# A change to a kernel

A Trainium2 kernel in raw Bass. Each change is traced through the code before it is run; then its result is given, and at the end why.

## The inputs

From the reference program:

~~~python
kernel_name = 'mk_prb_d2_jaxref_r8_3534d8'
~~~

The reference program's inputs, by name, type and shape:

~~~text
L0_attn_inputs: float32 [8, 1024, 128]
L0_attn_key_param_tokens: float32 [512, 128]
L0_attn_value_param_tokens: float32 [512, 128]
L0_ffn_norm_scale: float32 [128]
L0_ffn_wg: float32 [128, 16]
L0_ffn_bg: float32 [16]
L0_ffn_w1: float32 [16, 128, 256]
L0_ffn_b1: float32 [16, 256]
L0_ffn_w2: float32 [16, 128, 128]
L0_ffn_b2: float32 [16, 128]
L1_attn_Wq: float32 [128, 128]
L1_attn_Wk: float32 [128, 128]
L1_attn_Wv: float32 [128, 128]
L1_attn_Wb: float32 [128, 4]
L1_attn_conv_q_w: float32 [128, 1, 4]
L1_attn_conv_k_w: float32 [128, 1, 4]
L1_attn_conv_v_w: float32 [128, 1, 4]
L1_attn_rms_w: float32 [32]
L1_attn_Wo: float32 [128, 128]
L1_ffn_w_gate: float32 [352, 128]
L1_ffn_w_up: float32 [352, 128]
L1_ffn_w_down: float32 [128, 352]
~~~

## The kernel

This version passes the check below. Parts that the changes do not touch are left out, as marked.

~~~python
import math
from contextlib import ExitStack
import numpy as np
import concourse.bass as bass
from concourse import mybir
F32 = mybir.dt.float32
F32R = mybir.dt.float32r
BF16 = mybir.dt.bfloat16
I32 = mybir.dt.int32
ALU = mybir.AluOpType
ACT = mybir.ActivationFunctionType
AX = mybir.AxisListType.X
P = 128
BATCH, SEQ, DIM = 8, 1024, 128
TOKENS = BATCH * SEQ
TILE = 512
SUBS = TILE // P
TILES = TOKENS // TILE
NSUB = TOKENS // P
PARAMS = 512
PC = PARAMS // P
EXPERTS, TOPK = 16, 4
# ... lines 23 to 25 left out
HEADS, HD = 4, 32
TAPS = 4
CH = 32
# ... lines 29 to 31 left out
GROUP = 128
GROUPS = SEQ // GROUP
NCH = BATCH * GROUP // CH
# ... lines 35 to 40 left out
        self.eng, self.sem, self.base, self.n = eng, sem, base, 0
    def step(self, ins):
        self.n += 1
        ins.then_inc(self.sem, 1)
        self.eng.wait_ge(self.sem, self.base + self.n)
def wait_free(eng, sem, t, per_tile, depth=2):
    if isinstance(t, int) and t < depth:
        return
    eng.wait_ge(sem, (t - (depth - 1)) * per_tile)
def wait_landed(eng, sems, t, u, per_tile):
    eng.wait_ge(sems[u], (t // 2 + 1) * per_tile)
def wait_sent(eng, sems, t, u, per_tile):
    if isinstance(t, int) and t < 2:
        return
    eng.wait_ge(sems[u], (t // 2) * per_tile)
def wait_before_product(pe, passed, sem, value):
    pe.wait_ge(sem, value)
    pe.sem_inc(passed, 1)
def sweep(eng, tiles, stages, straight_steps=0):
    most = max(lag for lag, _ in stages)
    first = max(most + 2 + (most % 2), straight_steps)
# ... lines 62 to 78 left out
    chain.step(eng.tensor_reduce(scale, v(x), AX, ALU.max, apply_absolute_value=True))
# ... lines 80 to 90 left out
    chain.step(eng.tensor_reduce(scale, v(x), AX, ALU.max, apply_absolute_value=True))
# ... lines 92 to 102 left out
def two_blocks_kernel(nc, x, key, value, norm_scale, wg, bg, w1, b1, w2, b2,
                      Wq, Wk, Wv, Wb, conv_q, conv_k, conv_v, rms_w, Wo, w_gate, w_up, w_down, out):
    with ExitStack() as ctx:
        def keep(name, shape, dt=F32):
            return ctx.enter_context(nc.sbuf_tensor(name, shape, dt))
        def scratch(name, shape, dt=F32):
            return nc.dram_tensor(name, shape, dt, kind="Internal").ap()
        w = dict(
            setup_sems=[],
# ... lines 112 to 125 stand in the diff
            wgu=keep("wgu", [P, 2, FFN]),
            wd=keep("wds", [P, 3, DIM]),
            st=keep("st", [P, NSUB, 6]),
            mean=keep("mean", [P, NSUB]),
            rs=keep("rs", [P, NSUB]),
            rr=keep("rr", [P, NSUB]),
            upper=keep("upper", [P, 2, CH]),
        )
# ... lines 134 to 143 stand in the diff
        with ExitStack() as front:
            def hold(name, shape, dt=F32):
                return front.enter_context(nc.sbuf_tensor(name, shape, dt))
            f = dict(
                xmT=hold("xmT", [P, TOKENS]),
                gate=kept["gate"],
            )
            with nc.sbuf_tensor("xsT", [P, TOKENS], F32) as xsT, \
                    nc.sbuf_tensor("logits", [P, NSUB, EXPERTS], F32) as logits, \
                    nc.sbuf_tensor("top", [P, NSUB, 8], F32) as top:
                f.update(xsT=xsT, logits=logits, top=top)
# ... lines 155 to 160 stand in the diff
def setup_pass(nc, w, x, key, value, norm_scale, wg, bg, w1, b1, w2, b2,
               Wq, Wk, Wv, Wb, conv_q, conv_k, conv_v, rms_w, Wo, w_gate, w_up, w_down):
    with ExitStack() as ctx:
        def sb(name, shape, dt=F32):
            return ctx.enter_context(nc.sbuf_tensor(name, shape, dt))
        def sem(name):
            w["setup_sems"].append(ctx.enter_context(nc.semaphore(name)))
            return w["setup_sems"][-1]
        key_rows = sb("key_rows", [P, PC, DIM])
# ... lines 170 to 188 left out
        ps = [ctx.enter_context(nc.psum_tensor(f"setup_ps{i}", [P, 512], F32)) for i in range(7)]
        loaded, act_loaded = sem("setup_loaded"), sem("setup_act_loaded")
# ... lines 191 to 293 left out
                    dve.tensor_scalar(w["w1"][:, :, s, :], w1_split[:, :, s, :], scale_col[:, 0:1], None,
                                      ALU.mult).then_inc(chain_sem, 1)
                    chain.n += 1
                dve.tensor_scalar(w["gram_wg"][:, DIM:], wg_raw[:, :], scale_col[:, 0:1], None,
                                  ALU.mult).then_inc(chain_sem, 1)
# ... lines 299 to 306 left out
                dve.tensor_copy(w["keyT"][:, :], ps[0][:, :]).then_inc(taken, 1)
                dve.wait_ge(turned, 5)
                dve.tensor_copy(w["gram_wg"][:, 0:DIM], ps[1][:, 0:DIM]).then_inc(taken, 1)
                dve.wait_ge(turned, 6)
                dve.tensor_copy(w["b1"][:, 0, :], ps[2][:, 0:EXPERTS]).then_inc(taken, 1)
                dve.tensor_scalar(w["b1"][:, 1, :], ps[2][:, EXPERTS:2 * EXPERTS], 1.0, None,
                                  ALU.add).then_inc(taken, 1)
# ... lines 314 to 350 left out
    chain.step(dve.scalar_tensor_tensor(out=diff[:, :], in0=diff[:, :], scalar=0.25, in1=diff[:, :], op0=ALU.mult,
                                        op1=ALU.mult))
    chain.step(dve.tensor_tensor(tmp[:, :], m2e, m2o, ALU.add))
    chain.step(dve.scalar_tensor_tensor(out=var[:, :], in0=tmp[:, :], scalar=1.0 / DIM, in1=diff[:, :],
                                        op0=ALU.mult, op1=ALU.add))
def turn_pass(nc, w, f):
    with ExitStack() as ctx:
        def sb(name, shape, dt=F32):
            return ctx.enter_context(nc.sbuf_tensor(name, shape, dt))
        def sem(name):
            return ctx.enter_context(nc.semaphore(name))
# ... lines 362 to 372 left out
        tr = [ctx.enter_context(nc.psum_tensor(f"turn_m{i}", [P, TILE], F32)) for i in range(2)]
# ... lines 374 to 481 left out
        def sb(name, shape, dt=F32):
            return ctx.enter_context(nc.sbuf_tensor(name, shape, dt))
        def sem(name):
            return ctx.enter_context(nc.semaphore(name))
# ... lines 486 to 493 left out
        ps_g = [ctx.enter_context(nc.psum_tensor(f"tok_g{i}", [EXPERTS, TILE], F32)) for i in range(2)]
# ... lines 495 to 594 left out
def experts_pass(nc, w, f):
    with ExitStack() as ctx:
        def sb(name, shape, dt=F32):
            return ctx.enter_context(nc.sbuf_tensor(name, shape, dt))
        def sem(name):
            return ctx.enter_context(nc.semaphore(name))
# ... lines 601 to 621 left out
        E = EXPERTS
# ... lines 623 to 642 left out
                def step(t, parity, e, more):
                    n, cols = t * E + e, bass.ds(TILE * t, TILE)
                    if e == 0:
                        wait_free(sp, biased, t, 1)
                        sp.dma_start(gates[parity][:, :], f["gate"][:, cols]).then_inc(gates_loaded[parity], 16)
                    if before(t, e, 4):
                        sp.wait_ge(weighted, n - 3)
                    sp.dma_start(gate_row[e % 4][:, :], f["gate"][e:e + 1, cols].to_broadcast([P, TILE]))\
                      .then_inc(row_loaded[e % 4], 16)
# ... lines 652 to 687 left out
                def step(t, parity, e, more):
                    up(t, parity, e)
                    if before(t, e, 3):
                        tile, expert = before(t, e, 3)
                        down_proj(tile, parity if e >= 3 else 1 - parity, expert)
                    if e == 6 and not (isinstance(t, int) and t == 0):
                        turn_y(t - 1, 1 - parity)
                    if e == 9:
                        bias(t, parity)
# ... lines 697 to 748 left out
                def multiply(t, e):
                    u, n = e % 2, t * E + e
                    dve.wait_ge(a_glu, n + 1)
                    dve.wait_ge(b_cut, n + 1)
                    a = glu_a[e % 4][:, :]
                    dve.scalar_tensor_tensor(a, a, GLU_LIMIT, b_raw[u][:, :], ALU.min, ALU.mult)\
                       .then_inc(multiplied, 1)
# ... lines 756 to 767 left out
                    dve.tensor_tensor(w1_lo[:, e, :, :], w["w1"][:, e, :, :], w1_hi[:, e, :, :], ALU.subtract)\
# ... lines 769 to 781 left out
                def step(t, parity, e, more):
                    if isinstance(t, int) and t == 0 and e + 2 < E:
                        split(e + 2)
                    if e == 10 and not (isinstance(t, int) and t == 0):
                        count(t - 1)
                    if e == 11 and more:
                        split_tile(t + 1, 1 - parity)
                    if before(t, e, 1):
                        cut_b(*before(t, e, 1))
                    if before(t, e, 2):
                        weigh(*before(t, e, 2))
                    if before(t, e, 1):
                        multiply(*before(t, e, 1))
                    if e == 8 and not (isinstance(t, int) and t == 0):
                        add(t - 1, 1 - parity)
# ... lines 797 to 808 left out
def project_pass(nc, w, kept):
    with ExitStack() as ctx:
        def sb(name, shape, dt=F32):
            return ctx.enter_context(nc.sbuf_tensor(name, shape, dt))
        def sem(name):
            return ctx.enter_context(nc.semaphore(name))
# ... lines 815 to 826 left out
        conv_hi, conv_lo = sb("conv_hi", [P, 3, TAPS, DIM], F32R), sb("conv_lo", [P, 3, TAPS, DIM], F32R)
        wb_hi, wb_lo = sb("wb_hi", [P, HEADS, HD], F32R), sb("wb_lo", [P, HEADS, HD], F32R)
        weights_hi, weights_lo, nT_lo_ready = sem("weights_hi"), sem("weights_lo"), sem("nT_lo_ready")
# ... lines 830 to 836 stand in the diff
        kq_out = [sb(f"kq_out{i}", [P, 2, TILE]) for i in range(2)]
        v_out = [sb(f"v_out{i}", [P, TILE]) for i in range(2)]
        ps_n = ctx.enter_context(nc.psum_tensor("prj_n", [P, TILE], F32))
        ps_q = ctx.enter_context(nc.psum_tensor("prj_q", [P, TILE], F32))
        ps_k = [ctx.enter_context(nc.psum_tensor(f"prj_{i}", [P, TILE], F32)) for i in range(4)]
        chain_sem, to_root, rooted_all = sem("prj_chain"), sem("prj_to_root"), sem("prj_rooted")
        quant_chain, round_chain, head_chain = sem("quant_chain"), sem("round_chain"), sem("head_chain")
# ... lines 844 to 847 left out
        squared, to_square, n2_ready, rooted = sem("squared"), sem("to_square"), sem("n2_ready"), sem("n_rooted")
        out_ready, stored = sem("prj_out_ready"), [sem(f"prj_stored{i}") for i in range(2)]
# ... lines 850 to 852 left out
        def _(block):
# ... lines 854 to 859 left out
            def _(dve):
# ... lines 861 to 908 left out
                def gate(k):
                    def stage(t, u):
                        if k == 0:
                            wait_free(dve, out_ready, t, 3)
                        dve.wait_ge(squashed, 4 * t + k + 1)
                        dve.tensor_tensor(silu[k][u][:, :], ps_k[k][:, :], sig[k][u][:, :], ALU.mult)\
# ... lines 915 to 927 stand in the diff
                    def stage(t, u):
                        dve.wait_ge(squared, 2 * t + k + 1)
                        dve.tensor_reduce(n2[:, NT * k:NT * k + NT], sq[k][:, :].rearrange("p (n d) -> p n d", d=HD),
                                          AX, ALU.add).then_inc(head_chain, 1)
                    return stage
                def heads_scale(t, u):
                    dve.wait_ge(head_chain, 6 * t + 2)
                    dve.tensor_scalar(n2[:, 0:NT], n2[:, 0:NT], float(HD), None, ALU.mult).then_inc(n2_ready, 1)
                def heads_invert(t, u):
                    dve.wait_ge(rooted, t + 1)
                    dve.reciprocal(inv[:, :], root[:, :]).then_inc(head_chain, 1)
# ... lines 939 to 952 stand in the diff
                def lower_n(t, u):
                    dve.wait_ge(nT_ready, t + 1)
                    wait_free(dve, convolved, t, 4)
                    dve.tensor_tensor(nT_lo[u][:, HIST:], ps_n[:, :], nT_hi[u][:, HIST:], ALU.subtract)\
                       .then_inc(nT_lo_ready, 1)
                sweep(dve, TILES, [(2, heads_turn), (0, quant_max), (2, heads_sum(0)),
# ... lines 959 to 962 left out
            def _(act):
                for part in (nT_hi[0], nT_lo[0]):
                    act.activation(part[:, 0:HIST], w["ident"][:, 0:HIST], ACT.Copy, scale=0.0).then_inc(no_past, 1)
                for whole, hi in ((w["conv"], conv_hi), (w["wb"], wb_hi)):
                    act.activation(hi[:], whole[:], ACT.Copy).then_inc(weights_hi, 1)
                act.wait_ge(to_root, 1)
                act.activation(diff[:, :], tmp[:, :], ACT.Sqrt).then_inc(rooted_all, 1)
                def normalise(t, u):
                    wait_free(act, n_turned, t, 1)
                    wait_free(act, xq_scaled, t, 1)
                    for j in range(SUBS):
                        at = bass.ds(SUBS * t + j, 1)
# ... lines 975 to 983 stand in the diff
                        act.wait_ge(xq_ready, t)
                    act.activation(q_size[:, :], xq[u][:, :, :].rearrange("p c d -> p (c d)"), ACT.Abs)\
# ... lines 986 to 992 left out
                def keep_n(t, u):
                    act.wait_ge(n_turned, t + 1)
                    wait_free(act, convolved, t, 4)
                    act.activation(nT_hi[u][:, HIST:], ps_n[:, :], ACT.Copy).then_inc(nT_ready, 1)
# ... lines 997 to 1019 left out
            def _(pe):
# ... lines 1021 to 1038 left out
                def convolve(t, u, which):
# ... lines 1040 to 1044 left out
                    for k in which:
# ... lines 1046 to 1050 left out
                        mm.then_inc(convolved, 1)
# ... lines 1052 to 1058 left out
                sweep(pe, TILES, [(1, lambda t, u: convolve(t, u, (0,))), (0, turn), (1, lambda t, u: convolve(t, u, (1, 2))), (1, betas), (0, turn_q)])
            @block.sync
            def _(sp):
                def store_q(t, u):
                    sp.wait_ge(qT_ready, t + 1)
                    sp.dma_start(kept["xq"][:, bass.ds(TILE * t, TILE)], qT[u][:, :]).then_inc(q_stored[u], 16)
                def store(t, u):
                    sp.wait_ge(out_ready, 3 * t + 3)
# ... lines 1067 to 1077 stand in the diff
            return ctx.enter_context(nc.sbuf_tensor(name, shape, dt))
        def sem(name):
            return ctx.enter_context(nc.semaphore(name))
        def ps(name, shape):
            return ctx.enter_context(nc.psum_tensor(name, shape, F32))
# ... lines 1083 to 1096 stand in the diff
        rT = [sb(f"rT{h}", [P, HB, CH]) for h in range(2)]
        r = [sb(f"r{h}", [P, HB, CH]) for h in range(2)]
        mid = [sb(f"mid{h}", [P, HB, HD]) for h in range(2)]
# ... lines 1100 to 1159 stand in the diff
            def _(pool):
                fill = Chain(pool, eye_filled, 0)
                fill.step(pool.memset(eye[:, :, :], 0.0))
                fill.step(pool.affine_select(out=eye[:, :, :], in_=eye[:, :, :], compare_op=ALU.not_equal, fill=1.0,
                                             base=0, pattern=[[1, CH], [-1, CH]], channel_multiplier=0))
                for h in range(2):
                    pool.memset(S[h][:, :, :], 0.0).then_inc(zeroed, 1)
# ... lines 1167 to 1189 stand in the diff
                                wait_before_product(pe, passed, o_copied, at[h] - 1)
# ... lines 1191 to 1197 stand in the diff
                        if c == 0:
                            pe.wait_ge(t_ready, g + 1)
                        for h in range(2):
                            wait_before_product(pe, passed, r_ready, at[h] + 1)
# ... lines 1202 to 1208 stand in the diff
                            wait_before_product(pe, passed, mid_ready, at[h] + 1)
# ... lines 1210 to 1303 stand in the diff
                                  rT[h][:, :, :].rearrange("p b c -> p (b c)")).then_inc(r_ready, 1)
# ... lines 1305 to 1311 stand in the diff
                    dve.tensor_tensor(S[h][:, :, :], S[h][:, :, :], ps_s[h][:, :, 64:96], ALU.add)\
                       .then_inc(s_added, 1)
# ... lines 1314 to 1344 stand in the diff
            return ctx.enter_context(nc.sbuf_tensor(name, shape, dt))
        def sem(name):
            return ctx.enter_context(nc.semaphore(name))
        def ps(name, shape):
            return ctx.enter_context(nc.psum_tensor(name, shape, F32))
        NT = TILE // CH
# ... lines 1351 to 1353 left out
        rows, sq = sb("o_rows", [P, TILE]), sb("o_sq", [P, TILE])
# ... lines 1355 to 1369 left out
        turned, squared, m2_ready, rooted = sem("o_turned"), sem("o_squared"), sem("m2_ready"), sem("o_rooted")
# ... lines 1371 to 1374 left out
        down, final, stored = sem("ffn_down"), sem("final"), [sem(f"fin_stored{i}") for i in range(2)]
# ... lines 1376 to 1571 left out
~~~

## The check

Each version is built for the chip and then run in the instruction-level simulator with its race detector on. The run must end, and the outputs must be finite and agree with the reference within bounds. A version can fail by a data race, a semaphore race, a deadlock, NaN or inf, wrong values, a read of memory that it has not written, or a refusal by the build. The simulator fills memory that was never written with NaN and refuses most reads of bytes that still belong to an earlier tile. The race detector takes semaphore waits and drains, with what follows from them, as order. Queue order serves between TensorE's matmuls and transposes, except in the row-tile case below; on another engine it does not order a compute instruction's write after an earlier compute instruction's read, whatever the distance. It also counts as data races, when nothing orders them, two engines on one PSUM bank and 32-partition quadrant, reads included; two matmuls from different row tiles of one tiling mode into one bank and quadrant; and two Pool instructions in which different Q7 cores both read or both write the same 16 partitions, the cores being counted from each operand's start partition. A wait on an engine's compute instruction covers its earlier compute instructions. Most reads of SBUF or PSUM bytes last written under another tensor's name are refused, padding included.

## Change 1, to the kernel above

~~~diff
--- before.py
+++ after.py
@@ -112,14 +112,6 @@
             acc=keep("acc", [P, NSUB, DIM]),
             ident=keep("ident", [P, P]),
             ident16=keep("ident16", [P, P], BF16),
-            keyT=keep("keyT", [P, PARAMS]),
-            value=keep("value", [P, PC, DIM]),
-            gram_wg=keep("gram_wg", [P, DIM + EXPERTS]),
-            bg=keep("bg_rows", [P, EXPERTS]),
-            w1=keep("w1s", [P, EXPERTS, 2, DIM]),
-            w2=keep("w2s", [P, EXPERTS, DIM]),
-            b1=keep("b1s", [P, 2, EXPERTS]),
-            b2=keep("b2s", [EXPERTS, DIM]),
             conv=keep("convs", [P, 3, TAPS, DIM]),
             wb=keep("wbs", [P, HEADS, HD]),
             wo=keep("wos", [P, DIM]),
@@ -134,10 +126,24 @@
         kept = dict(
             kq=scratch("kq_scratch", [P, 2, TOKENS]),
             k=scratch("k_scratch", [P, TOKENS]),
+            kr=scratch("k_rows_scratch", [P, TOKENS]),
             v=scratch("v_scratch", [P, TOKENS]),
             xq=scratch("xq_scratch", [P, TOKENS]),
             o=scratch("o_scratch", [P, TOKENS]),
             gate=scratch("gate_scratch", [EXPERTS, TOKENS]),
+        )
+        early = ctx.enter_context(ExitStack())
+        def first(name, shape, dt=F32):
+            return early.enter_context(nc.sbuf_tensor(name, shape, dt))
+        w.update(
+            keyT=first("keyT", [P, PARAMS]),
+            value=first("value", [P, PC, DIM]),
+            gram_wg=first("gram_wg", [P, DIM + EXPERTS]),
+            bg=first("bg_rows", [P, EXPERTS]),
+            w1=first("w1s", [P, EXPERTS, 2, DIM]),
+            w2=first("w2s", [P, EXPERTS, DIM]),
+            b1=first("b1s", [P, 2, EXPERTS]),
+            b2=first("b2s", [EXPERTS, DIM]),
         )
         setup_pass(nc, w, x, key, value, norm_scale, wg, bg, w1, b1, w2, b2,
                    Wq, Wk, Wv, Wb, conv_q, conv_k, conv_v, rms_w, Wo, w_gate, w_up, w_down)
@@ -155,6 +161,7 @@
                 turn_pass(nc, w, f)
                 tokens_pass(nc, w, f)
             experts_pass(nc, w, f)
+        early.close()
         project_pass(nc, w, kept)
         delta_pass(nc, w, kept)
         finish_pass(nc, w, kept, out)
@@ -830,7 +837,8 @@
         qT = [sb(f"qT{i}", [P, TILE]) for i in range(2)]
         sig = [[sb(f"sig{k}_{i}", [P, TILE]) for i in range(2)] for k in range(4)]
         silu = [[sb(f"silu{k}_{i}", [P, TILE]) for i in range(2)] for k in range(3)]
-        rows = [sb(f"rows{k}", [P, TILE]) for k in range(2)]
+        q_rows = sb("q_rows", [P, TILE])
+        k_rows = [sb(f"k_rows{i}", [P, TILE]) for i in range(2)]
         sq = [sb(f"sq{k}", [P, TILE]) for k in range(2)]
         n2, root, inv = sb("n2", [P, 2 * NT]), sb("root_n", [P, 2 * NT]), sb("inv_n", [P, 2 * NT])
         k_out = [sb(f"k_out{i}", [P, TILE]) for i in range(2)]
@@ -915,13 +923,13 @@
                            .then_inc(freed, 1)
                     return stage
                 def heads_turn(t, u):
-                    wait_sent(dve, stored, t, u, 48)
+                    wait_sent(dve, stored, t, u, 64)
                     dve.wait_ge(freed, 3 * t + 3)
                     dve.wait_ge(squashed, 4 * t + 4)
                     if not (isinstance(t, int) and t == 0):
                         dve.wait_ge(out_ready, 3 * t)
-                    for k in range(2):
-                        dve.transpose(rows[k][:, :], silu[k][u][:, :]).then_inc(to_square, 1)
+                    for k, rows in enumerate((q_rows, k_rows[u])):
+                        dve.transpose(rows[:, :], silu[k][u][:, :]).then_inc(to_square, 1)
                     dve.tensor_tensor(v_out[u][:, :], silu[2][u][:, :], sig[3][u][:, :], ALU.mult)\
                        .then_inc(out_ready, 1)
                 def heads_sum(k):
@@ -939,14 +947,14 @@
                 def heads_divide(k):
                     def stage(t, u):
                         dve.wait_ge(head_chain, 6 * t + 3)
-                        r = rows[k][:, :].rearrange("p (n d) -> p n d", d=HD)
+                        r = (q_rows, k_rows[u])[k][:, :].rearrange("p (n d) -> p n d", d=HD)
                         dve.tensor_tensor(r, r, inv[:, NT * k:NT * k + NT].unsqueeze(2).to_broadcast([P, NT, HD]),
                                           ALU.mult).then_inc(head_chain, 1)
                     return stage
                 def heads_back(t, u):
                     dve.wait_ge(head_chain, 6 * t + 5)
-                    dve.transpose(k_out[u][:, :], rows[1][:, :]).then_inc(head_chain, 1)
-                    dve.transpose(kq_out[u][:, 1, :], rows[0][:, :]).then_inc(out_ready, 1)
+                    dve.transpose(k_out[u][:, :], k_rows[u][:, :]).then_inc(head_chain, 1)
+                    dve.transpose(kq_out[u][:, 1, :], q_rows[:, :]).then_inc(out_ready, 1)
                     dve.wait_ge(head_chain, 6 * t + 6)
                     dve.tensor_tensor(kq_out[u][:, 0, :], k_out[u][:, :], sig[3][u][:, :], ALU.mult)\
                        .then_inc(out_ready, 1)
@@ -975,9 +983,9 @@
                         act.activation(xn[u][:, j, :], acc[:, at, :].rearrange("p a d -> p (a d)"), ACT.Identity,
                                        scale=rs[:, at], bias=shift[:, at]).then_inc(xn_ready, 1)
                 def square(t, u):
-                    for k in range(2):
+                    for k, rows in enumerate((q_rows, k_rows[u])):
                         act.wait_ge(to_square, 2 * t + k + 1)
-                        act.activation(sq[k][:, :], rows[k][:, :], ACT.Square).then_inc(squared, 1)
+                        act.activation(sq[k][:, :], rows[:, :], ACT.Square).then_inc(squared, 1)
                 def size(t, u):
                     act.wait_ge(xq_scaled, t + 1)
                     if not (isinstance(t, int) and t == 0):
@@ -1067,11 +1075,12 @@
                     cols = bass.ds(TILE * t, TILE)
                     sp.dma_start(kept["v"][:, cols], v_out[u][:, :]).then_inc(stored[u], 16)
                     sp.dma_start(kept["k"][:, cols], k_out[u][:, :]).then_inc(stored[u], 16)
+                    sp.dma_start(kept["kr"][:, cols], k_rows[u][:, :]).then_inc(stored[u], 16)
                     sp.dma_start(kept["kq"][:, :, cols], kq_out[u][:, :, :]).then_inc(stored[u], 16)
                 sweep(sp, TILES, [(0, store_q), (2, store)])
                 for u in range(2):
                     sp.wait_ge(q_stored[u], 16 * TILES // 2)
-                    sp.wait_ge(stored[u], 48 * TILES // 2)
+                    sp.wait_ge(stored[u], 64 * TILES // 2)
 def delta_pass(nc, w, kept):
     with ExitStack() as ctx:
         def sb(name, shape, dt=F32):
@@ -1083,14 +1092,14 @@
         CG = GROUP // CH
         HB = BATCH // 2
         k_in = [sb(f"k_in{i}", [P, NCH, CH]) for i in range(2)]
-        kq_in = [sb(f"kq_in{i}", [P, 2, NCH, CH]) for i in range(2)]
+        kq_in = [sb(f"kq_in{i}", [P, 2, NCH, CH]) for i in range(4)]
         v_in = [sb(f"v_in{i}", [P, NCH, CH]) for i in range(2)]
-        lt = sb("lt", [P, NCH, CH])
-        lower = sb("lower", [P, CH, CH])
-        tinv = sb("tinv", [P, CH, CH])
-        prod = sb("solve_prod", [P, 2, CH, CH])
+        lt = sb("lt", [P, CH, NCH])
+        lower = [sb(f"lower{i}", [P, CH, CH]) for i in range(2)]
+        tinv = [sb(f"tinv{i}", [P, CH, CH]) for i in range(2)]
+        prod = [sb(f"solve_prod{i}", [P, CH, CH]) for i in range(2)]
         tt = [sb(f"tt{i}", [P, NCH, CH]) for i in range(2)]
-        ak = [sb(f"ak{i}", [P, 2, NCH, CH]) for i in range(2)]
+        ak = [sb(f"ak{i}", [P, 2, NCH, CH]) for i in range(4)]
         o_buf = [sb(f"o_buf{i}", [P, NCH, CH]) for i in range(2)]
         S = [sb(f"S{h}", [P, HB, HD]) for h in range(2)]
         ST = [sb(f"ST{h}", [P, HB, HD]) for h in range(2)]
@@ -1100,60 +1109,68 @@
         ps_g = [ps(f"dl_g{i}", [P, 8, 2, CH]) for i in range(2)]
         ps_s = [ps(f"dl_s{h}", [P, HB, 128]) for h in range(2)]
         ps_m = [ps(f"dl_m{h}", [P, HB, CH]) for h in range(2)]
-        loaded, grammed, gram_taken = [sem(f"dl_loaded{i}") for i in range(2)], sem("grammed"), sem("gram_taken")
-        k_turned, l_turned, eyed, solve = sem("k_turned"), sem("l_turned"), sem("eyed"), sem("solve")
+        k_loaded, v_loaded = [sem(f"dl_k_loaded{i}") for i in range(2)], [sem(f"dl_v_loaded{i}") for i in range(2)]
+        grammed, gram_taken, lt_copied = sem("grammed"), sem("gram_taken"), sem("lt_copied")
+        l_turned, eyed, solve = sem("l_turned"), sem("eyed"), [sem(f"solve{i}") for i in range(2)]
         t_ready, zeroed, passed = sem("t_ready"), sem("dl_zeroed"), sem("dl_passed")
         read_s, rt_ready, r_ready = sem("read_s"), sem("rt_ready"), sem("r_ready")
         mid_done, mid_ready, out_done = sem("mid_done"), sem("mid_ready"), sem("out_done")
         s_added, st_ready, o_copied, o_stored = sem("s_added"), sem("st_ready"), sem("o_copied"), [sem(f"o_stored{i}") for i in range(2)]
         eye, eye_filled = sb("eye", [P, CH, CH]), sem("eye_filled")
         STEPS = 2 * CG
-        GRAM_PLACES = {0: (0, 1, 2, 3)}
-        def pieces(j):
-            n = CH - 1 - j
-            return [(j + 1, CH)] if n * (j + 1) < SPLIT_FROM else [(j + 1, j + 1 + n // 2), (j + 1 + n // 2, CH)]
-        SPLIT_FROM = 120
-        SOLVED = [2 * sum(len(pieces(i)) for i in range(j)) for j in range(CH)]
-        SOLVE = SOLVED[CH - 1]
-        def share_out(first):
-            weight = [(1, 4, 1, 1)[k % 4] for k in range(2 * first, 4 * CG)]
-            cost = [60 * len(pieces(j)) + (CH - 1 - j) * (j + 1) for j in range(CH - 1)]
-            shares, j = [], 0
-            for k in range(len(weight)):
-                until = sum(cost) * sum(weight[:k + 1]) / sum(weight)
-                start = j
-                while j < CH - 1 and sum(cost[:j + 1]) <= until + 0.5 * cost[j]:
-                    j += 1
-                shares.append(range(start, CH - 1 if k == len(weight) - 1 else j))
-            return shares
+        QUARTERS = 4
+        HALF = 15
+        ALONE = 6
+        SOLVE = 2 * (CH - 1)
+        GRAM_PLACES = {0: (0, 1), 1: (2, 3)}
         def heads():
             return [slice(HD * h, HD * h + HD) for h in range(HEADS)]
         def cols(ap, g):
-            return ap.rearrange("p (b g t) -> p b g t", b=BATCH, g=GROUPS)[:, :, bass.ds(g, 1), :]\
+            return ap.rearrange("p (b g t) -> p b g t", b=BATCH, g=GROUPS)[:, :, g:g + 1, :]\
                      .rearrange("p b a t -> p b (a t)")
-        def program(eng, step):
-            for s in range(4):
-                step(s, s % 2, True, s > 0)
-            with eng.Fori(2, GROUPS // 2) as i:
-                for u in range(2):
-                    step(2 * i + u, u, True, True)
-            step(GROUPS, 0, False, True)
+        def share_out(costs):
+            weight = [(1, 4, 1, 1)[k % 4] for k in range(4 * CG)]
+            shares, j = [], 0
+            for k in range(len(weight)):
+                until = sum(costs) * sum(weight[:k + 1]) / sum(weight)
+                start = j
+                while j < len(costs) and sum(costs[:j + 1]) <= until + 0.5 * costs[j]:
+                    j += 1
+                shares.append(range(start, len(costs) if k == len(weight) - 1 else j))
+            return shares
         @nc_block(nc)
         def _(block):
             @block.sync
             def _(sp):
-                def step(g, u, prepare, scan):
-                    if prepare:
-                        wide = "p (b c) t -> p b (c t)"
-                        wait_free(sp, k_turned, g, 1)
-                        sp.dma_start(k_in[u][:, :, :].rearrange(wide, c=CG), cols(kept["k"], g)).then_inc(loaded[u], 16)
-                        wait_free(sp, read_s, g, STEPS)
-                        for a in range(2):
-                            sp.dma_start(kq_in[u][:, a, :, :].rearrange(wide, c=CG), cols(kept["kq"][:, a, :], g))\
-                              .then_inc(loaded[u], 16)
-                        wait_free(sp, rt_ready, g, STEPS)
-                        sp.dma_start(v_in[u][:, :, :].rearrange(wide, c=CG), cols(kept["v"], g)).then_inc(loaded[u], 16)
-                program(sp, step)
+                wide = "p (b c) t -> p b (c t)"
+                def load_k(g):
+                    if g >= 2:
+                        sp.wait_ge(grammed, QUARTERS * (g - 1))
+                    sp.dma_start(k_in[g % 2][:, :, :].rearrange(wide, c=CG), cols(kept["k"], g))\
+                      .then_inc(k_loaded[g % 2], 16)
+                    if g >= 4:
+                        sp.wait_ge(read_s, STEPS * (g - 3))
+                    for a in range(2):
+                        sp.dma_start(kq_in[g % 4][:, a, :, :].rearrange(wide, c=CG), cols(kept["kq"][:, a, :], g))\
+                          .then_inc(k_loaded[g % 2], 16)
+                    if g >= 4:
+                        sp.wait_ge(out_done, STEPS * (g - 3))
+                    sp.dma_start(ak[g % 4][:, 1, :, :].rearrange(wide, c=CG), cols(kept["kr"], g))\
+                      .then_inc(k_loaded[g % 2], 16)
+                def load_v(g):
+                    if g >= 2:
+                        sp.wait_ge(rt_ready, STEPS * (g - 1))
+                    sp.dma_start(v_in[g % 2][:, :, :].rearrange(wide, c=CG), cols(kept["v"], g))\
+                      .then_inc(v_loaded[g % 2], 16)
+                load_k(0)
+                load_k(1)
+                load_v(0)
+                load_k(2)
+                for g in range(GROUPS):
+                    if g + 1 < GROUPS:
+                        load_v(g + 1)
+                    if g + 3 < GROUPS:
+                        load_k(g + 3)
                 for u in range(2):
                     sp.wait_ge(o_stored[u], 16 * GROUPS // 2)
             @block.gpsimd
@@ -1167,23 +1184,27 @@
                     pool.memset(ST[h][:, :, :], 0.0).then_inc(zeroed, 1)
             @block.tensor
             def _(pe):
-                def gram(g, u, quarters):
+                def gram(g, quarters):
                     if quarters[0] == 0:
-                        wait_landed(pe, loaded, g, u, 64)
+                        pe.wait_ge(k_loaded[g % 2], 64 * (g // 2 + 1))
                     for quarter in quarters:
-                        if not (isinstance(g, int) and g == 0 and quarter < 2):
-                            wait_before_product(pe, passed, gram_taken, 8 * g + 2 * quarter - 2)
+                        n = QUARTERS * g + quarter
+                        if n >= 2:
+                            wait_before_product(pe, passed, lt_copied, n - 1)
+                            wait_before_product(pe, passed, gram_taken, n - 1)
                         for i in range(8):
-                            n = 8 * quarter + i
                             for rows in heads():
-                                mm = pe.matmul(ps_g[quarter % 2][rows, i, :, :], k_in[u][rows, n, :],
-                                               kq_in[u][rows, :, n, :], start=True, stop=True)
+                                mm = pe.matmul(ps_g[quarter % 2][rows, i, :, :], k_in[g % 2][rows, 8 * quarter + i, :],
+                                               kq_in[g % 4][rows, :, 8 * quarter + i, :], start=True, stop=True)
                         mm.then_inc(grammed, 1)
-                def scan(g, u, while_waiting):
+                def scan(g):
+                    def while_waiting(place):
+                        if g + 2 < GROUPS and place in GRAM_PLACES:
+                            gram(g + 2, GRAM_PLACES[place])
                     for c in range(CG):
                         at = [g * STEPS + 2 * c + h for h in range(2)]
                         for h in range(2):
-                            if isinstance(g, int) and g == 0 and c == 0:
+                            if g == 0 and c == 0:
                                 pe.wait_ge(zeroed, 4)
                             else:
                                 pe.wait_ge(st_ready, at[h] - 1)
@@ -1191,7 +1212,7 @@
                             for b in range(HB):
                                 n = (HB * h + b) * CG + c
                                 for rows in heads():
-                                    mm = pe.matmul(ps_s[h][rows, b, 0:64], ST[h][rows, b, :], kq_in[u][rows, :, n, :],
+                                    mm = pe.matmul(ps_s[h][rows, b, 0:64], ST[h][rows, b, :], kq_in[g % 4][rows, :, n, :],
                                                    start=(b == 0), stop=False, skip_group_check=True)
                             mm.then_inc(read_s, 1)
                         while_waiting(2 * c)
@@ -1202,7 +1223,7 @@
                             for b in range(HB):
                                 n = (HB * h + b) * CG + c
                                 for rows in heads():
-                                    mm = pe.matmul(ps_m[h][rows, b, :], tt[u][rows, n, :], r[h][rows, b, :],
+                                    mm = pe.matmul(ps_m[h][rows, b, :], tt[g % 2][rows, n, :], r[h][rows, b, :],
                                                    start=True, stop=True)
                             mm.then_inc(mid_done, 1)
                         for h in range(2):
@@ -1210,94 +1231,107 @@
                             for b in range(HB):
                                 n = (HB * h + b) * CG + c
                                 for rows in heads():
-                                    mm = pe.matmul(ps_s[h][rows, b, 32:96], mid[h][rows, b, :], ak[u][rows, :, n, :],
+                                    mm = pe.matmul(ps_s[h][rows, b, 32:96], mid[h][rows, b, :], ak[g % 4][rows, :, n, :],
                                                    start=False, stop=(b == HB - 1), skip_group_check=True)
                             mm.then_inc(out_done, 1)
                         while_waiting(2 * c + 1)
-                def step(s, u, prepare, scan_too):
-                    if not scan_too:
-                        gram(s, u, range(4))
-                        return
-                    def while_waiting(place):
-                        if prepare and place in GRAM_PLACES:
-                            gram(s, u, GRAM_PLACES[place])
-                    scan(s - 1, 1 - u, while_waiting)
-                program(pe, step)
+                gram(0, range(QUARTERS))
+                gram(1, range(QUARTERS))
+                for g in range(GROUPS):
+                    scan(g)
             @block.scalar
             def _(act):
-                def step(s, u, prepare, scan_too):
-                    g = s - 1
-                    if prepare:
-                        if not (isinstance(s, int) and s == 0):
-                            act.wait_ge(t_ready, s)
-                        act.activation(tinv[:, :, :], eye[:, :, :], ACT.Copy).then_inc(eyed, 1)
-                    if scan_too:
-                        wait_sent(act, o_stored, g, 1 - u, 16)
-                        for c in range(CG):
-                            at = [g * STEPS + 2 * c + h for h in range(2)]
-                            for h in range(2):
-                                act.wait_ge(mid_done, at[h] + 1)
-                                if not (isinstance(g, int) and g == 0 and c == 0):
-                                    act.wait_ge(out_done, at[h] - 1)
-                                act.activation(mid[h][:, :, :], ps_m[h][:, :, :], ACT.Copy).then_inc(mid_ready, 1)
-                            for h in range(2):
-                                act.wait_ge(s_added, at[h] + 1)
-                                chunks = o_buf[1 - u][:, :, :].rearrange("p (b c) t -> p b c t", c=CG)
-                                act.activation(chunks[:, HB * h:HB * h + HB, c, :], ps_s[h][:, :, 32:64], ACT.Copy)\
-                                   .then_inc(o_copied, 1)
-                        act.wait_ge(o_copied, STEPS * s)
-                        act.dma_start(cols(kept["o"], g),
-                                      o_buf[1 - u][:, :, :].rearrange("p (b c) t -> p b (c t)", c=CG))\
-                           .then_inc(o_stored[1 - u], 16)
+                def set_eye(g):
+                    if g >= 2:
+                        act.wait_ge(t_ready, g - 1)
+                    act.activation(tinv[g % 2][:, :, :], eye[:, :, :], ACT.Copy).then_inc(eyed, 1)
+                def copy_gram(g, quarters):
+                    if quarters[0] == 0 and g >= 1:
+                        act.wait_ge(l_turned, g)
+                    for quarter in quarters:
+                        act.wait_ge(grammed, QUARTERS * g + quarter + 1)
+                        act.activation(lt[:, :, 8 * quarter:8 * quarter + 8].rearrange("p c n -> p n c"),
+                                       ps_g[quarter % 2][:, :, 0, :], ACT.Copy).then_inc(lt_copied, 1)
+                def scan(g):
+                    if g >= 2:
+                        act.wait_ge(o_stored[g % 2], 16 * (g // 2))
+                    if g + 2 < GROUPS:
+                        set_eye(g + 2)
+                    for c in range(CG):
+                        at = [g * STEPS + 2 * c + h for h in range(2)]
+                        if g + 2 < GROUPS and 2 * c in GRAM_PLACES:
+                            copy_gram(g + 2, GRAM_PLACES[2 * c])
+                        for h in range(2):
+                            act.wait_ge(mid_done, at[h] + 1)
+                            if not (g == 0 and c == 0):
+                                act.wait_ge(out_done, at[h] - 1)
+                            act.activation(mid[h][:, :, :], ps_m[h][:, :, :], ACT.Copy).then_inc(mid_ready, 1)
+                        for h in range(2):
+                            act.wait_ge(s_added, at[h] + 1)
+                            chunks = o_buf[g % 2][:, :, :].rearrange("p (b c) t -> p b c t", c=CG)
+                            act.activation(chunks[:, HB * h:HB * h + HB, c, :], ps_s[h][:, :, 32:64], ACT.Copy)\
+                               .then_inc(o_copied, 1)
+                        if g + 2 < GROUPS and 2 * c + 1 in GRAM_PLACES:
+                            copy_gram(g + 2, GRAM_PLACES[2 * c + 1])
+                    act.wait_ge(o_copied, STEPS * (g + 1))
+                    act.dma_start(cols(kept["o"], g),
+                                  o_buf[g % 2][:, :, :].rearrange("p (b c) t -> p b (c t)", c=CG))\
+                       .then_inc(o_stored[g % 2], 16)
                 act.wait_ge(eye_filled, 2)
-                program(act, step)
+                set_eye(0)
+                set_eye(1)
+                copy_gram(0, range(QUARTERS))
+                copy_gram(1, range(QUARTERS))
+                for g in range(GROUPS):
+                    scan(g)
             @block.vector
             def _(dve):
-                def take_gram(s, u, quarters):
-                    if quarters[0] == 0:
-                        wait_free(dve, out_done, s, STEPS)
-                        if not (isinstance(s, int) and s == 0):
-                            dve.wait_ge(l_turned, s)
-                    for quarter in quarters:
-                        dve.wait_ge(grammed, 4 * s + quarter + 1)
-                        part = slice(8 * quarter, 8 * quarter + 8)
-                        for a, dst in ((0, lt[:, part, :]), (1, ak[u][:, 0, part, :])):
-                            dve.tensor_tensor(dst, ps_g[quarter % 2][:, :, a, :],
-                                              w["upper"][:, a, :].unsqueeze(1).to_broadcast([P, 8, CH]), ALU.mult)\
-                               .then_inc(gram_taken, 1)
-                def turn_gram(s, u):
-                    dve.transpose(ak[u][:, 1, :, :].rearrange("p n d -> p (n d)"),
-                                  k_in[u][:, :, :].rearrange("p n c -> p (n c)")).then_inc(k_turned, 1)
-                    dve.wait_ge(gram_taken, 8 * s + 8)
-                    if not (isinstance(s, int) and s == 0):
-                        dve.wait_ge(solve, SOLVE * s)
-                    dve.transpose(lower[:, :, :], lt[:, :, :].rearrange("p n c -> p c n")).then_inc(l_turned, 1)
-                    dve.wait_ge(l_turned, s + 1)
-                    dve.wait_ge(eyed, s + 1)
-                def eliminate(s, columns):
-                    for j in columns:
-                        m, parts, before = j + 1, pieces(j), SOLVE * s + SOLVED[j]
-                        area = lambda a, b: prod[:, j % 2, a:b, 0:m]
-                        if j > 0:
-                            dve.wait_ge(solve, before - len(pieces(j - 1)) + 1)
-                        for a, b in parts:
-                            dve.tensor_tensor(area(a, b), lower[:, a:b, j:j + 1].to_broadcast([P, b - a, m]),
-                                              tinv[:, j:j + 1, 0:m].to_broadcast([P, b - a, m]), ALU.mult)\
-                               .then_inc(solve, 1)
-                        for i, (a, b) in enumerate(parts):
-                            dve.wait_ge(solve, before + i + 1)
-                            dve.tensor_tensor(tinv[:, a:b, 0:m], tinv[:, a:b, 0:m], area(a, b), ALU.subtract)\
-                               .then_inc(solve, 1)
-                def turn_t(s, u):
-                    wait_free(dve, mid_done, s, STEPS)
-                    dve.transpose(tt[u][:, :, :].rearrange("p n i -> p i n"), tinv[:, :, :]).then_inc(t_ready, 1)
-                def residue(g, u, c, h):
+                def take_gram(g, quarter):
+                    if quarter == 0 and g >= 4:
+                        dve.wait_ge(out_done, STEPS * (g - 3))
+                    part = slice(8 * quarter, 8 * quarter + 8)
+                    dve.wait_ge(grammed, QUARTERS * g + quarter + 1)
+                    dve.tensor_tensor(ak[g % 4][:, 0, part, :], ps_g[quarter % 2][:, :, 1, :],
+                                      w["upper"][:, 1, :].unsqueeze(1).to_broadcast([P, 8, CH]), ALU.mult)\
+                       .then_inc(gram_taken, 1)
+                def turn_gram(g):
+                    dve.wait_ge(lt_copied, QUARTERS * (g + 1))
+                    dve.transpose(lower[g % 2][:, :, :].rearrange("p c i -> p (c i)"),
+                                  lt[:, :, :].rearrange("p c n -> p (c n)")).then_inc(l_turned, 1)
+                    dve.wait_ge(l_turned, g + 1)
+                    dve.wait_ge(eyed, g + 1)
+                def multiply(g, j):
+                    m, n = j + 1, CH - 1 - j
+                    if j > 0:
+                        dve.wait_ge(solve[g % 2], SOLVE * (g // 2) + 2 * j)
+                    dve.tensor_tensor(prod[g % 2][:, m:, 0:m], lower[g % 2][:, m:, j:m].to_broadcast([P, n, m]),
+                                      tinv[g % 2][:, j:m, 0:m].to_broadcast([P, n, m]), ALU.mult)\
+                       .then_inc(solve[g % 2], 1)
+                def subtract(g, j):
+                    m = j + 1
+                    dve.wait_ge(solve[g % 2], SOLVE * (g // 2) + 2 * j + 1)
+                    dve.tensor_tensor(tinv[g % 2][:, m:, 0:m], tinv[g % 2][:, m:, 0:m], prod[g % 2][:, m:, 0:m],
+                                      ALU.subtract).then_inc(solve[g % 2], 1)
+                def eliminate(*columns):
+                    for g, j in columns:
+                        multiply(g, j)
+                    for g, j in columns:
+                        subtract(g, j)
+                def turn_t(g):
+                    dve.wait_ge(solve[g % 2], SOLVE * (g // 2 + 1))
+                    if g >= 2:
+                        dve.wait_ge(mid_done, STEPS * (g - 1))
+                    dve.transpose(tt[g % 2][:, :, :].rearrange("p n i -> p i n"), tinv[g % 2][:, :, :])\
+                       .then_inc(t_ready, 1)
+                def residue(g, c, h):
                     at = g * STEPS + 2 * c + h
                     dve.wait_ge(read_s, at + 1)
-                    if not (isinstance(g, int) and g == 0 and c == 0):
+                    if c == 0 and h == 0:
+                        dve.wait_ge(v_loaded[g % 2], 16 * (g // 2 + 1))
+                    if not (g == 0 and c == 0):
                         dve.wait_ge(r_ready, at - 1)
                         dve.wait_ge(mid_done, at - 1)
-                    v = v_in[u][:, :, :].rearrange("p (b c) t -> p b c t", c=CG)[:, HB * h:HB * h + HB, c, :]
+                    v = v_in[g % 2][:, :, :].rearrange("p (b c) t -> p b c t", c=CG)[:, HB * h:HB * h + HB, c, :]
                     dve.tensor_tensor(rT[h][:, :, :], v, ps_s[h][:, :, 0:32], ALU.subtract).then_inc(rt_ready, 1)
                     dve.wait_ge(rt_ready, at + 1)
                     dve.transpose(r[h][:, :, :].rearrange("p b v -> p (b v)"),
@@ -1305,7 +1339,7 @@
                 def update(g, c, h):
                     at = g * STEPS + 2 * c + h
                     dve.wait_ge(out_done, at + 1)
-                    if isinstance(g, int) and g == 0 and c == 0:
+                    if g == 0 and c == 0:
                         dve.wait_ge(zeroed, 4)
                     else:
                         dve.wait_ge(st_ready, at - 1)
@@ -1314,31 +1348,66 @@
                     dve.wait_ge(s_added, at + 1)
                     dve.transpose(ST[h][:, :, :].rearrange("p b v -> p (b v)"),
                                   S[h][:, :, :].rearrange("p b d -> p (b d)")).then_inc(st_ready, 1)
-                def step(s, u, prepare, scan_too):
-                    slots = 2 * CG
-                    first = 1 if scan_too else 0
-                    if prepare and not scan_too:
-                        take_gram(s, u, range(4))
-                        turn_gram(s, u)
-                    todo = iter(share_out(first))
-                    for i in range(slots):
-                        for h in range(2):
-                            if scan_too:
-                                if i % 2 == 0:
-                                    residue(s - 1, 1 - u, i // 2, h)
-                                else:
-                                    update(s - 1, i // 2, h)
-                            if h == 1 and scan_too and prepare and i in GRAM_PLACES:
-                                take_gram(s, u, GRAM_PLACES[i])
-                                if i == first - 1:
-                                    turn_gram(s, u)
-                            if prepare and i >= first:
-                                eliminate(s, next(todo))
-                    if prepare:
-                        dve.wait_ge(solve, SOLVE * (s + 1))
-                    if prepare:
-                        turn_t(s, u)
-                program(dve, step)
+                def cost(*columns):
+                    return sum(70 * (3 - len(columns)) + (CH - 1 - j) * (j + 1) for _, j in columns)
+                def scan(g):
+                    late, soon = g + 1, g + 2
+                    alone = [(late, j) for j in range(HALF, CH - 1)] if late < GROUPS else []
+                    beside = [(soon, j) for j in range(HALF)] if soon < GROUPS else []
+                    takes = QUARTERS if beside else 0
+                    pairs = len(alone) - ALONE if beside else 0
+                    costs, kinds = [], []
+                    for i, column in enumerate(alone[:len(alone) - pairs]):
+                        kinds.append(("alone", column))
+                        costs.append(cost(column))
+                        if 1 <= i < 1 + takes:
+                            kinds.append(("take", i - 1))
+                            costs.append(330)
+                    if beside:
+                        kinds.append(("turn", soon))
+                        costs.append(1200)
+                    for column, other in zip(alone[len(alone) - pairs:], beside):
+                        kinds.append(("pair", (column, other)))
+                        costs.append(cost(column, other))
+                    if alone:
+                        kinds.append(("inverse", late))
+                        costs.append(1850)
+                    for column in beside[pairs:]:
+                        kinds.append(("alone", column))
+                        costs.append(cost(column))
+                    shares = share_out(costs)
+                    for k in range(4 * CG):
+                        if k % 4 < 2:
+                            residue(g, k // 4, k % 2)
+                        else:
+                            update(g, k // 4, k % 2)
+                        for at in shares[k]:
+                            kind, what = kinds[at]
+                            if kind == "alone":
+                                eliminate(what)
+                            elif kind == "pair":
+                                eliminate(*what)
+                            elif kind == "take":
+                                take_gram(soon, what)
+                            elif kind == "turn":
+                                turn_gram(what)
+                            else:
+                                turn_t(what)
+                for quarter in range(QUARTERS):
+                    take_gram(0, quarter)
+                turn_gram(0)
+                for j in range(ALONE):
+                    eliminate((0, j))
+                    if j < QUARTERS:
+                        take_gram(1, j)
+                turn_gram(1)
+                for j in range(HALF):
+                    eliminate((0, ALONE + j), (1, j))
+                for j in range(ALONE + HALF, CH - 1):
+                    eliminate((0, j))
+                turn_t(0)
+                for g in range(GROUPS):
+                    scan(g)
 def finish_pass(nc, w, kept, out):
     with ExitStack() as ctx:
         def sb(name, shape, dt=F32):
~~~

### Trace

1. Hunks in order.
   - Expert weights (`keyT` … `b2`) move from `keep` to a stack `early`, closed before `project_pass`. A scratch `kr` is added.
   - Project pass: `rows` becomes `q_rows` and a two-slot `k_rows`. `stored` goes from 48 to 64 per tile. `heads_turn`, `heads_divide`, `heads_back` and `square` follow. A store into `kr` is added.
   - Delta pass buffers: `kq_in` and `ak` get four slots; `lower`, `tinv` and `prod` get two; `lt` is laid out `[P, CH, NCH]`.
   - Delta pass semaphores: `k_loaded`, `v_loaded`, `lt_copied` and two `solve` replace `loaded`, `k_turned` and one `solve`.
   - SP: unrolled loads over 8 groups. TensorE: gram two groups ahead, indices by `g`.
   - ScalarE: `copy_gram` now reads half of `ps_g` into `lt`. VectorE: `take_gram` reads only the other half, and a new schedule pairs two inverses.

2. Does closing `early` free bytes still read? The printed project and delta code reads `ident`, `conv`, `wb`, `upper`, none of them in `early`. The allocations are nested last in, first out: `front` ends inside `early`, and `early` ends before the later passes allocate. Later names rewrite the bytes before reading them. No fault in the printed lines.

3. Space. `kq_in` and `ak` are 8 KiB a slot, so 32 KiB each. With `k_in` 8, `v_in` 8, `lt` 4, `lower` 8, `tinv` 8, `prod` 8, `tt` 8, `o_buf` 8 and `eye` 4, the listed delta tensors take 128 KiB, plus a few KiB for the states. About 29 KiB is given back by `early`. `acc` is 32 KiB and the other printed kept tensors are small, so the sum is well below the roughly 208 KiB that the Trainium skill (SBUF) gives as usable.

4. `k_rows` lifetime. Tile 0 writes `k_rows[0]`, and division makes `head_chain` 5. `heads_back` waits `6 * t + 5` and then raises `out_ready` to 3; SP waits `3 * t + 3` before its four stores. Tile 2 writes the slot again after `wait_sent(dve, stored, t, u, 64)`, which is 64, all four stores of tile 0. Tile 14 waits for 448, seven tiles of that parity. The end waits 512, which is 8 × 64. The reads by `square` precede `heads_sum`, which waits on `squared`. This closes.

5. Does `kr` hold what `ak[..., 1]` used to hold? `k_out` is the 32×32 block transpose of `k_rows`, and the old code block-transposed `k_in` back. Blocks start on multiples of 32 tokens, so loading `kr` by `cols` gives the same `[32h+t, n, d]`. Equal.

6. Loads. `load_k(2)` waits `grammed` 4, so `k_in[0]` has been read, and TensorE has already passed its wait of 64 on `k_loaded[0]`. For g = 4, `kq_in[0]` waits `read_s` 8 and `ak[0]` waits `out_done` 8, both group 0 complete (STEPS = 8). For g = 7 the value is 32, group 3. TensorE's gram wait `64 * (g // 2 + 1)` counts one k, two kq and one kr DMA. `v_in` waits `rt_ready` 8 for g = 2. These close.

7. Does dropping the mask on `lt` change values? `lower[n, i, j]` is read only at `lower[g % 2][:, m:, j:m]`, rows beyond j, and the mask served the other triangle. The line that fills `upper` is left out; a mask of ones in the used triangle is what its name and use show. The new transpose takes `[t1, n]` blocks for each c, which gives the same `lower`.

8. Do the waits cycle? In the prologue, `copy_gram(1, ...)` waits `l_turned` 1, which VectorE raises in `turn_gram(0)` before its `take_gram(1, 0)`. In scan 0 the costs total 12066, a unit of about 431. Share 0 holds column 15. Share 1 holds column 16, take 0, column 17, take 1, column 18. Take 2 falls in share 2, after `update(0, 0, 0)`, and take 3 in share 4. Takes 0 and 1 need the grams at place 0, which precede r; takes 2 and 3 need place 1, which follows `out_done` of c = 0, and both residues of c = 0 stand earlier. ScalarE copies quarters 0 and 1 before `mid`, and TensorE issues those grams before needing `mid_ready`. For g = 6 and 7 no grams are issued and none are awaited. No cycle.

9. The solver. `multiply(g, j)` waits `SOLVE * (g // 2) + 2 * j`, and `subtract` one more. A pair touches two semaphores and different slots. The next use of `prod` and `tinv` in a slot comes after `turn_t`, which waits for the full `solve`; `set_eye(g)` waits `t_ready` g − 1. Ordered.

10. `ps_g` now has two readers. Its shape `[P, 8, 2, CH]` is 8 × 2 × 32 × 4 = 2048 bytes, exactly one bank, over all four quadrants. ScalarE does:
   `act.wait_ge(grammed, QUARTERS * g + quarter + 1)` and then reads `ps_g[quarter % 2][:, :, 0, :]`.
   VectorE does:
   `dve.wait_ge(grammed, QUARTERS * g + quarter + 1)` and then reads `ps_g[quarter % 2][:, :, 1, :]`.
   Is there any order between these two? For g = 0, quarter 0, both wait for `grammed` 1, and nothing more. ScalarE's earlier waits are `eye_filled` 2. VectorE does not wait `lt_copied` until `turn_gram`, `dve.wait_ge(lt_copied, QUARTERS * (g + 1))`, after all four takes. ScalarE never waits `gram_taken`; only TensorE does, before overwriting the bank.

11. Could TensorE's waits order the pair indirectly? Gram n = 2 waits `lt_copied` 1 and `gram_taken` 1, which orders both readers of quarter 0 before the quarter 2 write to that bank. It says nothing of quarter 0's readers against each other. The same holds in the middle: for g = 4, quarter 1, both engines wait for `grammed` 18. VectorE's `out_done` wait there concerns `ak`, and ScalarE's `l_turned` wait concerns `lt`. Still unordered. The old code had VectorE alone read both halves.

12. Does reading disjoint columns excuse it? The Trainium skill (PSUM) says that a ScalarE read and a VectorE read in one bank and quadrant collide, disjoint columns included, and the check counts reads. By contrast, the `ps_s` readers are ordered: ScalarE waits `s_added` before its read, and TensorE waits `o_copied` before the next products. The gram bank has no such line.

13. Operands: the ScalarE copy reads fp32 PSUM and writes a strided SBUF view, legal; `lower[..., j:m]` broadcasts a size-one dim; Pool touches no PSUM. No earlier build refusal is seen.

14. Weighing: the projection change, the buffer rotation, the schedule and the arithmetic all close. The unordered reads of one `ps_g` bank by ScalarE and VectorE occur for every quarter of every group, from the first, on one shared `grammed` value. The forecast is a data race by PSUM bank conflict.

Verdict before the run: it fails with a data race (chance of passing: 4 in 100).

### Result

The version failed with a data race.

~~~text
PsumBankConflict: PSUM bank conflict (core 0): Activation READ(dl_g0) and the earlier DVE READ(dl_g0) both use PSUM bank 0, partitions 0-31, and nothing orders them: the earlier instruction is DVE instruction #1728 and engine Activation is only synchronized with DVE instructions through #1727.
Prior Instruction I-11645 : DVE TensorTensor wait:S[grammed]>=1 out=[dt.float32@ak0_set:[[2048, 128], [1, 256]]] in=[dt.float32@dl_g0_set+32:[[512, 128], [64, 8], [1, 32]], dt.float32@upper_set+32:[[64, 128], [0, 8], [1, 32]]] op=AluOpType.mult  update:S[gram_taken]++1
Current Instruction I-11220 : ACT Activation wait:S[grammed]>=1 out=[dt.float32@lt_set:[[1024, 128], [1, 8], [32, 32]]] in=[dt.float32@dl_g0_set:[[512, 128], [64, 8], [1, 32]], 0, 1, 0] func=ActivationFunctionType.Copy  update:S[lt_copied]++1
~~~

## Trying a fix

Steps 10 to 12 found this: the Activation READ(dl_g0) is `copy_gram`, the earlier DVE READ(dl_g0) is `take_gram`, both at `S[grammed]>=1`. A repair that keeps both readers on the bank must have both reads ordered in every quarter; making ScalarE follow `gram_taken` avoids blocking take 2 ahead of `update(g, 0, 1)`.

~~~diff
--- before.py
+++ after.py
@@ -1251,4 +1251,5 @@
                     for quarter in quarters:
                         act.wait_ge(grammed, QUARTERS * g + quarter + 1)
+                        act.wait_ge(gram_taken, QUARTERS * g + quarter + 1)
                         act.activation(lt[:, :, 8 * quarter:8 * quarter + 8].rearrange("p c n -> p n c"),
                                        ps_g[quarter % 2][:, :, 0, :], ACT.Copy).then_inc(lt_copied, 1)
~~~

Each copy now follows its take, and TensorE's two waits order reuse of the bank. The risk is a cycle. The costs sum to 12766, not 12066, so takes 0 and 1 fall in share 1, take 2 in share 2 and take 3 in share 3. Takes 0 and 1 precede the first `out_done` wait; takes 2 and 3 need only copies 0 and 1. No cycle follows; a hidden second fault remains possible. Chance of passing: 86 in 100.

The patched version passed the check.

The run confirms that the added wait removes the conflict with no cycle in the simulator; the patched version was not run on a chip. It cures the fault and gives up the overlap of copy and take on a quarter. The `grammed` wait in `copy_gram` and TensorE's `gram_taken` wait are now implied. Two forecast claims are too strong: `update` has not the first `out_done` wait, as `take_gram` has `if quarter == 0 and g >= 4:`, and takes 2 and 3 need `mid_ready` too, not only copies.

## Why change 1 failed

The deciding rule stands in the check and on the PSUM page of the Trainium skill: two engines may not use one bank and quadrant at once, reads and disjoint columns included. Before the change VectorE alone read both halves, so the bank had no second reader. A chip would be harmed if the reads overlap: that page measured such reads raising `PSUM_COLLISION`, with colliding readers mostly getting wrong data.

The trace in hindsight. The verdict was right. Steps 10 to 12 decided it and hold.

Step 14 is false in "for every quarter of every group". By the shares, the take of quarter 2 in a scan runs at `k == 2`, before the update of h = 1. ScalarE copies that quarter only after `act.wait_ge(s_added, at[h] + 1)` for both h, so quarter 2 of groups 2 to 7 was already ordered. Quarters 0, 1 and 3 stayed unordered, as did all four of groups 0 and 1.

Step 8 also miscounts. `cost` adds 70 for each column of a pair, 140 a pair, and 140 for each column alone; the costs total 12766, as the forecast of the try has it, a unit of about 456. Take 3 then falls in share 3, after `update(0, 0, 1)`, and not in share 4. The other shares that it names and its finding of no cycle stand.

Step 7 rested on the left-out fill of `upper`, and step 3 left `FFN` unsized. The patched version neither masks `lt` nor changes a buffer, and its pass settles both for the simulator.

To carry over. When a change splits the reading of one PSUM bank and quadrant between ScalarE and VectorE, look for an order between the two readers, by a wait of one on the other's read or, as for quarter 2, on a later compute instruction of that engine, or through a chain of other waits: a shared wait on the matmul and disjoint columns give no order. When adding a wait, check that the reader it awaits does not itself depend on later work of the waiting engine.
